# A change to a kernel

A Trainium2 kernel in raw Bass. Each change is traced through the code before it is run; then its result is given, and at the end why.

## The inputs

From the reference program:

~~~python
kernel_name = 'mk_adj_ffn_d1_adj_r2_1a12fd'
~~~

The reference program's inputs, by name, type and shape:

~~~text
x: float32 [1354, 256]
adj: int32 [1354, 1354]
L0_gnn_W_self: float32 [256, 256]
L0_gnn_b_self: float32 [256]
L0_gnn_W_nb: float32 [256, 256]
L0_gnn_b_nb: float32 [256]
L0_gnn_W_comb: float32 [512, 256]
L0_gnn_b_comb: float32 [256]
L0_ffn_positions: float32 [128, 256]
L0_ffn_scales: float32 [128]
L0_ffn_value_weight: float32 [128, 256, 256]
L0_ffn_out_W: float32 [256, 256]
L0_ffn_out_b: float32 [256]
~~~

## The kernel

This version passes the check below. Parts that the changes do not touch are left out, as marked.

~~~python
from contextlib import ExitStack
import concourse.bass as bass
from concourse import mybir
F32 = mybir.dt.float32
F32R = mybir.dt.float32r
BF16 = mybir.dt.bfloat16
I32 = mybir.dt.int32
ALU = mybir.AluOpType
ACT = mybir.ActivationFunctionType
P = 128
EPS = 1e-5
SOFTEN = 0.1
LOWEST = -3.0e38
PAIR = 2
PLAIN = 3
SETS = 4
ADJ_RING = 3
WARMING = (4, 2, 3)
REST_LOADS = 3
EARLY_RESIDUALS = 8
SPLIT_CROSS = 9
SOFTENED = (9, 10)
GROUP = 4
MASKS_MADE_AT = (6, 8, 12, 12)
MASKS_AT = (8, 10)
WEIGHED = (3, 4, 5, 6, 0, 7, 8, 1, 9, 10, 2)
A11, A12, A21, A22, S1, S2, S3, S4 = range(8)
B11, B12, B21, B22, T1, T2, T3, T4 = range(8)
PRODUCTS = ((A12, B21), (S4, B22), (A11, B11), (S1, T1), (S2, T2), (A22, T4), (S3, T3))
FRONT = 5
RAMP = ((0, 0), (1, 0), (0, 1), (1, 1), (2, 0), (3, 0), (2, 1), (3, 1))
def gnn_ffn(nc, x, adj, W_self, b_self, W_nb, b_nb, W_comb, b_comb,
            positions, scales, value_weight, out_W, out_b, out):
    T, D = x.shape
    N = value_weight.shape[0]
    K = D // P
    TILES = -(-T // P)
    FULL = T // P
    TAIL = T - FULL * P
    LAST = TILES - 1
    CHUNKS = N // PAIR
    FINAL = CHUNKS - 1
    assert D == 2 * P and N == P and TAIL and TILES == PLAIN + 2 * SETS and CHUNKS % 2 == 0
    def rows(t):
        return P if t < FULL else TAIL
    def tiles_of(q):
        return PLAIN + 2 * q, PLAIN + 2 * q + 1
    x_v = x[0:FULL * P, :].rearrange("(t p) d -> p t d", p=P)
    V_v = value_weight.rearrange("n (p k) e -> p n (k e)", k=K)
    ctx = ExitStack()
    with ctx:
        def sb(name, shape, dt=F32):
            return ctx.enter_context(nc.sbuf_tensor(name, shape, dt))
        def sem(name):
            return ctx.enter_context(nc.semaphore(name))
        x_sb = sb("x_sb", [P, TILES, D])
        normed = sb("normed", [P, TILES, D])
        skip = sb("skip", [P, TILES, D])
        PLAIN_AT = SETS * 8 * P
        t_hi = sb("t_hi", [P, PLAIN_AT + PLAIN * D], F32R)
        t_lo = sb("t_lo", [P, PLAIN_AT + PLAIN * D], F32R)
        y_hi = sb("y_hi", [P, TILES, D + 2], F32R)
        y_lo = sb("y_lo", [P, TILES, D], F32R)
        adj_sb = sb("adj_sb", [P, ADJ_RING, T], I32)
        mask = sb("mask", [P, 2, TILES * P], BF16)
        maskT = sb("maskT", [P, 2, TILES, P], F32R)
        attn = sb("attn", [P, TILES, N])
        attn_cur = sb("attn_cur", [P, 2, TILES, PAIR])
        v_raw = sb("v_raw", [P, 2, PAIR, K * D])
        v_mix = sb("v_mix", [P, 4, PAIR, P])
        v_hi0 = sb("v_hi0", [P, 8, PAIR, P], F32R)
        v_lo0 = sb("v_lo0", [P, 8, PAIR, P], F32R)
        early = sb("early", [P, 12 * D])
        w_self = early[:, 0:2 * D].rearrange("p (k d) -> p k d", k=K)
        w_nb = early[:, 2 * D:4 * D].rearrange("p (k d) -> p k d", k=K)
        w_comb = early[:, 4 * D:8 * D].rearrange("p (w k d) -> p w k d", w=2, k=K)
        wT = early[:, 8 * D:12 * D].rearrange("p (w o k d) -> p w o k d", w=2, o=K, k=K)
        plain_acc = early[:, 0:PLAIN * PAIR * D].rearrange("p (t n d) -> p t n d", t=PLAIN, n=PAIR)
        xs = early[:, 6 * D:10 * D].rearrange("p (t k c) -> p t k c", t=4, k=K)
        s_mix = early[:, 10 * D:12 * D].rearrange("p (b c) -> p b c", b=4)
        w_out = sb("w_out", [P, K, D])
        pos = sb("pos", [P, D])
        b_cols = sb("b_cols", [P, 2, K])
        b_comb_bc = sb("b_comb_bc", [P, D])
        b_out_bc = sb("b_out_bc", [P, D])
        scales_bc = sb("scales_bc", [P, N])
        w12_hi = sb("w12_hi", [P, K, 2 * D], F32R)
        w12_lo = sb("w12_lo", [P, K, 2 * D], F32R)
        woT = sb("woT", [P, K, D])
        posT = sb("posT", [P, K, N])
        posT_sq = sb("posT_sq", [P, K, N])
        posT_hi = sb("posT_hi", [P, K, N], F32R)
        posT_lo = sb("posT_lo", [P, K, N], F32R)
        SHARE = 32
        pos_norm = sb("pos_norm", [2 * SHARE, N], F32R)
        shares = sb("shares", [2 * SHARE, P], F32R)
        bias_bc = sb("bias_bc", [P, D])
        b_rep = sb("b_rep", [P, 2, K, P])
        ident = sb("ident", [P, P])
        ident16 = sb("ident16", [P, P], BF16)
        ones = sb("ones", [P, P])
        eps = sb("eps", [P, 1])
        stats = sb("stats", [P, TILES, 6])
        mv = sb("mv", [P, TILES, 2])
# ... lines 105 to 112 left out
        oT = sb("oT", [P, 3, K, P])
        flat = lambda tensor: tensor[:].rearrange("p t d -> p (t d)")
        xT_hi = t_hi[:, 0:K * T].rearrange("p (k t) -> p k t", k=K)
        xT_lo = t_lo[:, 0:K * T].rearrange("p (k t) -> p k t", k=K)
# ... lines 117 to 121 left out
        result = [b_rep[:, 0].rearrange("p k c -> p (k c)"), b_rep[:, 1].rearrange("p k c -> p (k c)"), bias_bc[:],
                  b_comb_bc[:]]
        RESULTS = len(result)
        ps = ctx.enter_context(nc.psum_tensor("ps", [P, 8 * 512], F32))
        bank = [ps[:, 512 * i:512 * (i + 1)] for i in range(8)]
        w_self_in = sem("w_self_in")
        w_nb_in = sem("w_nb_in")
        w_comb_in = [sem("w_comb_in0"), sem("w_comb_in1")]
        pos_in = sem("pos_in")
        b_cols_in = sem("b_cols_in")
        b_comb_in = sem("b_comb_in")
        x_in = [sem(f"x_in{g}") for g in range(3)]
        rest_in = sem("rest_in")
        adj_in = [sem(f"adj_in{r}") for r in range(ADJ_RING)]
        v_in = [sem(f"v_in{b}") for b in range(2)]
        consts_made = sem("consts_made")
        consts_step = sem("consts_step")
        bias_spread = sem("bias_spread")
        pos_hi_made = sem("pos_hi_made")
        pos_lo_made = sem("pos_lo_made")
        shares_made = sem("shares_made")
        weights_turned = sem("weights_turned")
        weights_act = sem("weights_act")
        weights_dve = sem("weights_dve")
        weights_mult = sem("weights_mult")
        dve_step = sem("dve_step")
        pool_step = sem("pool_step")
        moments1 = sem("moments1")
        std1 = sem("std1")
        scale1 = sem("scale1")
        norm1 = sem("norm1")
        turned1 = sem("turned1")
        xT1_hi = sem("xT1_hi")
        xT1_lo = sem("xT1_lo")
        proj = sem("proj")
        y_hi_made = sem("y_hi_made")
        y_made = sem("y_made")
        mask_made = sem("mask_made")
        mask_turned = sem("mask_turned")
        maskT_made = sem("maskT_made")
        agg = sem("agg")
        agg_read = sem("agg_read")
        moments2 = sem("moments2")
        std2 = sem("std2")
        scale2 = sem("scale2")
        norm2 = sem("norm2")
        turned2 = sem("turned2")
        xs_made = sem("xs_made")
        xT2_hi = sem("xT2_hi")
        xT2_lo = sem("xT2_lo")
        s_mixed = sem("s_mixed")
        s_hi_made = sem("s_hi_made")
        pair_made = sem("pair_made")
        cross = sem("cross")
        dist2 = sem("dist2")
        rooted = sem("rooted")
        dist = sem("dist")
        inter = sem("inter")
        negated = sem("negated")
        exped = sem("exped")
        total_inv = sem("total_inv")
        attn_made = sem("attn_made")
        z_norm_made = sem("z_norm_made")
        residual_made = sem("residual_made")
        v_mixed = sem("v_mixed")
        v_hi_raw = sem("v_hi_raw")
        v_hi_mix = sem("v_hi_mix")
        v_made = sem("v_made")
        attn_cur_made = sem("attn_cur_made")
        set_done = sem("set_done")
        set_half = sem("set_half")
        set_rear = sem("set_rear")
        set_added = sem("set_added")
        plain_done = sem("plain_done")
        plain_scaled = sem("plain_scaled")
        plain_added = sem("plain_added")
        sum_pool = sem("sum_pool")
        sum_dve = sem("sum_dve")
        o_turned = sem("o_turned")
        oT_made = sem("oT_made")
        o_mult = sem("o_mult")
        result_made = sem("result_made")
        stored = [sem(f"stored{r}") for r in range(RESULTS)]
        block = ctx.enter_context(nc.Block())
        def tok(t):
            return slice(t * P, t * P + rows(t))
        wT_bank = [bank[3], bank[4]]
        w12_bank = [bank[2], bank[7]]
        bias_bank = bank[5]
        pos_bank, out_w_bank = bank[6], bank[6]
        mask_banks = (bank[3], bank[4])
        turn1_bank = [bank[0], bank[1]]
        proj_bank = [bank[2], bank[7], bank[5], bank[6]]
        agg_bank = [bank[0], bank[1]]
        turn2_bank = [bank[2] if t % 2 == 0 else bank[7] for t in range(TILES)]
        CROSS = K * P
        plain_bank = bank[7]
        groups = [slice(0, GROUP), slice(GROUP, 2 * GROUP), slice(2 * GROUP, TILES)]
        def block_at(q, j):
            at = j * 2 * P if q % 2 else 14 * P + (6 - j) * 2 * P
            return ps[:, at:at + 2 * P]
        def five_at(q, h, e, r):
            at = (0, 4 * P)[h] if q % 2 else (18 * P, 14 * P)[h]
            return ps[0:r, at:at + 10 * P].rearrange("p (b n c) -> p b n c", b=FRONT, n=PAIR)[:, :, e]
        FIRST = [{0: 4, 1: 3, 2: 2, 3: 1, 4: 0}, {0: 0, 1: 1, 2: 2, 3: 3, 4: 4}]
        SECOND = [{2: 4, 3: 3, 4: 2, 5: 1, 6: 0}, {2: 0, 3: 1, 4: 2, 5: 3, 6: 4}]
        def t_block(q, b):
            at = (q * 8 + b) * P
            return slice(at, at + P)
        def t_plain(t, k):
            at = PLAIN_AT + t * D + k * P
            return slice(at, at + P)
        def t_tile(t):
            at = PLAIN_AT + t * D if t < PLAIN else ((t - PLAIN) // 2 * 8 + (t - PLAIN) % 2 * 2) * P
            return slice(at, at + D)
        halves = lambda ap, r: ap[:, 0:K * P].rearrange("p (k c) -> p k c", k=K)[:, :, 0:r]
        def pair_sum(q, h):
            at = FIRST[q % 2] if h == 0 else SECOND[q % 2]
            a = set_acc[q][h]
            return (a[:, at[0]], a[:, at[1]]) if h == 0 else (a[:, at[2]], a[:, at[3]])
        def plain_sum(t):
            return plain_acc[:, t, 0, 0:P], plain_acc[:, t, 0, P:D]
        ENDS = [(0, plain_sum(0)), (3, pair_sum(0, 0)), (4, pair_sum(0, 1)),
                (1, plain_sum(1)), (5, pair_sum(1, 0)), (6, pair_sum(1, 1)),
                (2, plain_sum(2)), (7, pair_sum(2, 0)), (8, pair_sum(2, 1)),
                (9, pair_sum(3, 0)), (10, pair_sum(3, 1))]
        POOL_SUMS = 7
        end_bank = [bank[4], bank[5], bank[6], plain_bank]
        ENDING = len(end_bank)
        @block.sync
        def _(sp):
            for dst, src, signal in (
                    (x_sb[:, groups[0]], x_v[:, groups[0]], x_in[0]),
                    (x_sb[:, groups[1]], x_v[:, groups[1]], x_in[1]),
                    (b_cols[:, 0], b_self.rearrange("(p k) -> p k", k=K), b_cols_in),
                    (b_cols[:, 1], b_nb.rearrange("(p k) -> p k", k=K), b_cols_in),
                    (pos[:], positions, pos_in),
                    (b_comb_bc[:], b_comb.partition_broadcast(P), b_comb_in),
                    (x_sb[:, 2 * GROUP:FULL], x_v[:, 2 * GROUP:], x_in[2]),
                    (x_sb[0:TAIL, FULL, :], x[FULL * P:T, :], x_in[2])):
                sp.dma_start(dst, src).then_inc(signal, 16)
            for i in range(TILES):
                if i >= ADJ_RING:
                    sp.wait_ge(mask_made, i - ADJ_RING + 1)
                sp.dma_start(adj_sb[0:rows(i), i % ADJ_RING, :], adj[tok(i), :]).then_inc(adj_in[i % ADJ_RING], 16)
                if i < 2:
                    sp.dma_start(v_raw[:, i], V_v[:, i * PAIR:(i + 1) * PAIR]).then_inc(v_in[i], 16)
                if i == 1:
                    sp.dma_start(w_out[:], out_W.rearrange("(b p) d -> p b d", p=P)).then_inc(rest_in, 16)
                    sp.dma_start(b_out_bc[:], out_b.partition_broadcast(P)).then_inc(rest_in, 16)
                    sp.dma_start(scales_bc[:], scales.partition_broadcast(P)).then_inc(rest_in, 16)
            with nc.Fori(0, CHUNKS // 2 - 1, engines=[mybir.EngineType.SP]) as i:
                for b in range(2):
                    sp.wait_ge(v_made, i * 2 + (b + 1))
                    sp.dma_start(v_raw[:, b], V_v[:, bass.ds(i * (2 * PAIR) + (2 + b) * PAIR, PAIR)])\
                      .then_inc(v_in[b], 16)
            for j, (t, _) in enumerate(ENDS):
                sp.wait_ge(result_made, j + 1)
                sp.dma_start(out[tok(t), :], result[j % RESULTS][0:rows(t)]).then_inc(stored[j % RESULTS], 16)
            for r in range(RESULTS):
                sp.wait_ge(stored[r], 16 * len(range(r, TILES, RESULTS)))
        @block.gpsimd
        def _(pool):
            steps = [0]
            def then(ins):
                steps[0] += 1
                ins.then_inc(pool_step, 1)
                pool.wait_ge(pool_step, steps[0])
            nc.gpsimd.memset(ident[:], 0.0).then_inc(consts_step, 1)
            nc.gpsimd.memset(ident16[:], 0.0).then_inc(consts_step, 1)
            nc.gpsimd.memset(ones[:], 1.0).then_inc(consts_made, 1)
            nc.gpsimd.memset(eps[:], EPS).then_inc(consts_made, 1)
            nc.gpsimd.memset(mv[:, LAST], 0.0).then_inc(consts_made, 1)
            for n, m in enumerate((ident, ident16)):
                pool.wait_ge(consts_step, n + 1)
                nc.gpsimd.affine_select(out=m[:], in_=m[:], compare_op=ALU.not_equal, fill=1.0, base=0,
                                        pattern=[[-1, P]], channel_multiplier=1).then_inc(consts_made, 1)
            nc.gpsimd.memset(mask[:, :, T:], 0.0).then_inc(consts_made, 1)
            nc.gpsimd.memset(attn[:, LAST, :], 0.0).then_inc(consts_made, 1)
            nc.gpsimd.memset(normed[:, LAST, :], 0.0).then_inc(consts_step, 1)
            nc.gpsimd.memset(y_hi[:, :, D:D + 1].bitcast(F32), 1.0).then_inc(consts_made, 1)
            nc.gpsimd.memset(y_hi[:, :, D + 1:D + 2].bitcast(F32), 0.0).then_inc(consts_made, 1)
            nc.gpsimd.memset(shares[:].bitcast(F32), 1.0 / SHARE).then_inc(shares_made, 1)
            for t in range(TILES):
                r = rows(t)
                pool.wait_ge(scale1, min(t // GROUP, 2) + 1)
                if t == LAST:
                    pool.wait_ge(consts_step, 3)
                nc.gpsimd.tensor_scalar(normed[0:r, t], x_sb[0:r, t], rstd[0:r, t:t + 1], shift[0:r, t:t + 1],
                                        ALU.mult, ALU.add).then_inc(norm1, 1)
            raw_block = lambda b, j: v_raw[:, b, :, j * P:(j + 1) * P]
            def mix_experts(c):
                b = c % 2
                if c:
                    pool.wait_ge(v_made, c)
                nc.gpsimd.tensor_tensor(v_mix[:, 2], raw_block(b, B22), raw_block(b, B12), ALU.subtract)
                then(nc.gpsimd.tensor_tensor(v_mix[:, 0], raw_block(b, B12), raw_block(b, B11), ALU.subtract))
                then(nc.gpsimd.tensor_tensor(v_mix[:, 1], raw_block(b, B22), v_mix[:, 0], ALU.subtract))
                nc.gpsimd.tensor_tensor(v_mix[:, 3], v_mix[:, 1], raw_block(b, B21), ALU.subtract).then_inc(v_mixed, 1)
            def low_raw(b, parts=1):
                for n in range(parts):
                    e = slice(n * PAIR // parts, (n + 1) * PAIR // parts)
                    nc.gpsimd.tensor_tensor(v_lo[b][:, 0:4, e].rearrange("p j n c -> p n j c"),
                                            v_raw[:, b, e].rearrange("p n (j c) -> p n j c", j=4),
                                            v_hi[b][:, 0:4, e].bitcast(F32).rearrange("p j n c -> p n j c"),
                                            ALU.subtract)
            def low_mix(b, parts=1):
                for n in range(parts):
                    at, hi = slice(n * 4 // parts, (n + 1) * 4 // parts), slice(4 + n * 4 // parts, 4 + (n + 1) * 4 // parts)
                    last = nc.gpsimd.tensor_tensor(v_lo[b][:, hi], v_mix[:, at], v_hi[b][:, hi].bitcast(F32), ALU.subtract)
                last.then_inc(v_made, 1)
            def add_plain(t):
                return nc.gpsimd.tensor_tensor(plain_acc[:, t], plain_acc[:, t], scaled[t], ALU.add)
            def mix_tokens(q):
                t1, t2 = tiles_of(q)
                pool.wait_ge(xs_made, t2 + 1)
                if q >= 1:
                    pool.wait_ge(pair_made, q)
                a1, a2 = xs[:, t1 % 4], xs[:, t2 % 4]
                nc.gpsimd.tensor_tensor(s_mix[:, 2], a1[:, 0], a2[:, 0], ALU.subtract)
                then(nc.gpsimd.tensor_tensor(s_mix[:, 0], a2[:, 0], a2[:, 1], ALU.add))
                then(nc.gpsimd.tensor_tensor(s_mix[:, 1], s_mix[:, 0], a1[:, 0], ALU.subtract))
                nc.gpsimd.tensor_tensor(s_mix[:, 3], a1[:, 1], s_mix[:, 1], ALU.subtract).then_inc(s_mixed, 1)
            def low_tokens(q):
                pool.wait_ge(s_hi_made, q + 1)
                at = slice((q * 8 + 4) * P, (q * 8 + 8) * P)
                nc.gpsimd.tensor_tensor(t_lo[:, at], s_mix.rearrange("p b c -> p (b c)"), t_hi[:, at].bitcast(F32),
                                        ALU.subtract).then_inc(pair_made, 1)
            def low_turned(t):
                pool.wait_ge(xT2_hi, t + 1)
                nc.gpsimd.tensor_tensor(t_lo[:, t_tile(t)], xs[:, t % 4].rearrange("p k c -> p (k c)"),
                                        t_hi[:, t_tile(t)].bitcast(F32), ALU.subtract).then_inc(xT2_lo, 1)
            def residual(t):
                r = rows(t)
                pool.wait_ge(norm2, t + 1)
                nc.gpsimd.tensor_tensor(x_sb[0:r, t], x_sb[0:r, t], b_out_bc[0:r, :], ALU.add)\
                  .then_inc(residual_made, 1)
# ... lines 359 to 442 left out
            def end_plain(t):
                pool.wait_ge(plain_scaled, FINAL * PLAIN + t + 1)
                pool.wait_ge(plain_added, (FINAL - 2) * PLAIN + t + 1)
                then(add_plain(t))
                nc.gpsimd.tensor_tensor(plain_acc[:, t, 0], plain_acc[:, t, 0], plain_acc[:, t, 1], ALU.add)\
                  .then_inc(sum_pool, 1)
# ... lines 449 to 468 left out
        def _(act):
            def deviations(g):
                act.wait_ge(moments1, groups[g].stop)
                nc.scalar.activation(std[:, groups[g]], mv[:, groups[g], 1], ACT.Sqrt, bias=eps[:]).then_inc(std1, 1)
            def high_raw(b):
                nc.scalar.activation(v_hi[b][:, 0:4].rearrange("p j n c -> p n j c"),
                                     v_raw[:, b].rearrange("p n (j c) -> p n j c", j=4), ACT.Copy).then_inc(v_hi_raw, 1)
            def high_mix(b):
                nc.scalar.activation(v_hi[b][:, 4:8], v_mix[:], ACT.Copy).then_inc(v_hi_mix, 1)
            act.dma_start(w_self, W_self.rearrange("(p k) o -> p k o", k=K)).then_inc(w_self_in, 16)
            act.dma_start(w_nb, W_nb.rearrange("(p k) o -> p k o", k=K)).then_inc(w_nb_in, 16)
            for w in range(2):
                act.dma_start(w_comb[:, w], W_comb[w * D:(w + 1) * D, :].rearrange("(p k) o -> p k o", k=K))\
                   .then_inc(w_comb_in[w], 16)
            act.wait_ge(consts_made, 3)
            nc.scalar.activation(total[:, 0:1], eps[:], ACT.Sqrt)
            for w in range(2):
                act.wait_ge(weights_turned, w + 1)
                nc.scalar.activation(wT[:, w], wT_bank[w].rearrange("p (o k d) -> p o k d", o=K, k=K), ACT.Copy)\
                  .then_inc(weights_act, 1)
            deviations(0)
            for w in range(2):
                act.wait_ge(weights_mult, w + 1)
                nc.scalar.activation(w12_hi[:, :, w * D:(w + 1) * D],
                                     w12_bank[w].rearrange("p (k n) -> p k n", k=K), ACT.Copy)\
                  .then_inc(weights_act, 1)
            def high_tokens1(t):
                act.wait_ge(turned1, t + 1)
                nc.scalar.activation(xT_hi[:, :, tok(t)], halves(turn1_bank[t % 2], rows(t)), ACT.Copy)\
                  .then_inc(xT1_hi, 1)
            deviations(1)
            for t in range(2):
                high_tokens1(t)
            act.wait_ge(weights_turned, 3)
            pos_ps = pos_bank[:, 0:K * N].rearrange("p (k n) -> p k n", k=K)
            nc.scalar.activation(posT_sq[:], pos_ps, ACT.Square, scale=D ** -0.5).then_inc(weights_act, 1)
            nc.scalar.activation(posT[:], pos_ps, ACT.Copy, scale=-2.0 / D).then_inc(weights_act, 1)
            def evacuate_mask(i):
                act.wait_ge(mask_turned, i + 1)
                if i >= 2:
                    act.wait_ge(agg, i - 1)
                r = rows(i)
                for b, first, count in ((mask_banks[0], 0, 8), (mask_banks[1], 8, TILES - 8)):
                    src = b.bitcast(BF16).rearrange("p (j c) -> p j c", c=P)[:, 0:count, 0:r]
                    nc.scalar.activation(maskT[:, i % 2, first:first + count, 0:r], src, ACT.Copy)\
                      .then_inc(maskT_made, 1)
            for t in range(2, TILES + 2):
                if t < TILES:
                    high_tokens1(t)
                if t == 4:
                    deviations(2)
                u = t - 2
                r = rows(u)
                act.wait_ge(proj, u + 1)
                nc.scalar.activation(y_hi[0:r, u, 0:D], proj_bank[u % 4][0:r, D:2 * D], ACT.Copy)\
                  .then_inc(y_hi_made, 1)
                if t in MASKS_AT:
                    evacuate_mask(MASKS_AT.index(t))
                if t == 5:
                    act.wait_ge(weights_act, 6)
                    nc.scalar.activation(posT_hi[:], posT[:], ACT.Copy).then_inc(pos_hi_made, 1)
                if t == 7:
                    act.wait_ge(v_in[0], 16)
                    high_raw(0)
                if t == 11:
                    act.wait_ge(v_mixed, 1)
                    high_mix(0)
            def turned_tokens(t):
                act.wait_ge(turned2, t + 1)
                if t >= 4:
                    act.wait_ge(cross, t - 3)
                    act.wait_ge(xT2_lo, t - 3)
                if t - 4 >= PLAIN:
                    act.wait_ge(s_mixed, (t - 4 - PLAIN) // 2 + 1)
                src = turn2_bank[t][:, 0:K * P]
                nc.scalar.activation(xs[:, t % 4], src.rearrange("p (k c) -> p k c", k=K), ACT.Copy)\
                  .then_inc(xs_made, 1)
                nc.scalar.activation(t_hi[:, t_tile(t)], src, ACT.Copy).then_inc(xT2_hi, 1)
            def high_mixed_tokens(q):
                act.wait_ge(s_mixed, q + 1)
                nc.scalar.activation(t_hi[:, (q * 8 + 4) * P:(q * 8 + 8) * P], s_mix.rearrange("p b c -> p (b c)"),
                                     ACT.Copy).then_inc(s_hi_made, 1)
            def distances(t):
# ... lines 552 to 558 left out
                if t in SOFTENED:
                    root.then_inc(rooted, 1)
                    act.wait_ge(rooted, SOFTENED.index(t) + 1)
                    nc.scalar.activation(attn[0:r, t], attn[0:r, t], ACT.Copy, bias=SOFTEN).then_inc(dist, 1)
                else:
                    root.then_inc(dist, 1)
            def negate(a, b):
                r = rows(b - 1)
                act.wait_ge(inter, b)
                nc.scalar.activation(neg_max[0:r, a:b], peak[0:r, a:b], ACT.Copy, scale=-1.0).then_inc(negated, 1)
                act.wait_ge(negated, (5, 9, 10, 11).index(b) + 1)
            def exponents(a, b):
                negate(a, b)
                for t in range(a, b):
                    exponent(t)
            def exponent(t):
                r = rows(t)
                nc.scalar.activation(attn[0:r, t], attn[0:r, t], ACT.Exp, bias=neg_max[0:r, t:t + 1],
                                     accum_out=total[0:r, t:t + 1]).then_inc(exped, 1)
            def weights(t):
                r = rows(t)
                act.wait_ge(total_inv, t + 1)
                nc.scalar.activation(attn[0:r, t], attn[0:r, t], ACT.Copy, scale=total[0:r, t:t + 1])\
                  .then_inc(attn_made, 1)
            def scale_plain(to, t, cols):
                src = plain_bank.rearrange("p (j n c) -> p n j c", j=2, n=PAIR)
                for e in range(PAIR):
                    last = nc.scalar.activation(to[:, e].rearrange("p (j c) -> p j c", j=2), src[:, e], ACT.Copy,
                                                scale=cols(e))
                last.then_inc(plain_scaled, 1)
            def first_plain(t):
                act.wait_ge(plain_done, t + 1)
                act.wait_ge(attn_made, WEIGHED.index(t) + 1)
                scale_plain(plain_acc[:, t], t, lambda e: attn[:, t, e:e + 1])
            for s in range(TILES):
                r = rows(s)
                def deviation():
                    act.wait_ge(moments2, s + 1)
                    nc.scalar.activation(std[0:r, s:s + 1], mv[0:r, s, 1:2], ACT.Sqrt, bias=eps[0:r]).then_inc(std2, 1)
                def norm():
                    act.wait_ge(scale2, s + 1)
                    nc.scalar.activation(normed[0:r, s], x_sb[0:r, s], ACT.Identity, scale=rstd[0:r, s:s + 1],
                                         bias=shift[0:r, s:s + 1]).then_inc(norm2, 1)
# ... lines 602 to 654 left out
            def current(b, at):
                nc.scalar.activation(attn_cur[:, b], attn[:, :, at], ACT.Copy).then_inc(attn_cur_made, 1)
# ... lines 657 to 659 left out
            act.wait_ge(v_in[0], 32)
            act.wait_ge(set_done, RAMP.index((3, 0)) + 1)
            high_raw(0)
            act.wait_ge(v_mixed, 3)
# ... lines 664 to 720 left out
        def _(dve):
            steps = [0]
            def then(ins):
                steps[0] += 1
                ins.then_inc(dve_step, 1)
                dve.wait_ge(dve_step, steps[0])
            def moments(g):
                for t in range(TILES)[groups[g]]:
                    r = rows(t)
                    last = nc.vector.bn_stats(stats[0:r, t], x_sb[0:r, t])
                then(last)
                for t in range(TILES)[groups[g]]:
                    r = rows(t)
                    nc.vector.bn_aggr(mv[0:r, t], stats[0:r, t]).then_inc(moments1, 1)
            def scaling(g):
                dve.wait_ge(std1, g + 1)
                then(nc.vector.reciprocal(rstd[:, groups[g]], std[:, groups[g]]))
                nc.vector.scalar_tensor_tensor(shift[:, groups[g]], mv[:, groups[g], 0], -1.0, rstd[:, groups[g]],
                                               ALU.mult, ALU.mult).then_inc(scale1, 1)
            dve.wait_ge(x_in[0], 16)
            moments(0)
            scaling(0)
            dve.wait_ge(b_cols_in, 32)
            dve.wait_ge(consts_made, 3)
            for w in range(2):
                for k in range(K):
                    nc.vector.tensor_scalar(b_rep[:, w, k], ones[:], b_cols[:, w, k:k + 1], None, ALU.mult)\
                      .then_inc(bias_spread, 1)
            dve.wait_ge(x_in[1], 16)
            moments(1)
            for w in range(2):
                dve.wait_ge(weights_act, 3 + w)
                nc.vector.tensor_tensor(w12_lo[:, :, w * D:(w + 1) * D],
                                        w12_bank[w].rearrange("p (k n) -> p k n", k=K),
                                        w12_hi[:, :, w * D:(w + 1) * D].bitcast(F32), ALU.subtract)\
                  .then_inc(weights_dve, 1)
            def low_tokens1(t):
                dve.wait_ge(xT1_hi, t + 1)
                nc.vector.tensor_tensor(xT_lo[:, :, tok(t)], halves(turn1_bank[t % 2], rows(t)),
                                        xT_hi[:, :, tok(t)].bitcast(F32), ALU.subtract).then_inc(xT1_lo, 1)
            for t in range(2):
                low_tokens1(t)
            scaling(1)
            dve.wait_ge(weights_mult, 3)
            dve.wait_ge(b_comb_in, 16)
            then(nc.vector.tensor_tensor(bias_bc[:], bias_bank[:, 0:D], b_comb_bc[:], ALU.add))
            def make_mask(i):
                dve.wait_ge(adj_in[i % ADJ_RING], 16 * (i // ADJ_RING + 1))
                if i >= 2:
                    dve.wait_ge(mask_turned, i - 1)
                r = rows(i)
                nc.vector.tensor_scalar(mask[0:r, i % 2, 0:T], adj_sb[0:r, i % ADJ_RING, :], 0.0, None, ALU.is_gt)\
                  .then_inc(mask_made, 1)
            for t in range(2, TILES + 2):
                if t < TILES:
                    low_tokens1(t)
                if t == 4:
                    scaling(2)
                u = t - 2
                r = rows(u)
                dve.wait_ge(y_hi_made, u + 1)
                nc.vector.tensor_tensor(y_lo[0:r, u], proj_bank[u % 4][0:r, D:2 * D],
                                        y_hi[0:r, u, 0:D].bitcast(F32), ALU.subtract)
                nc.vector.tensor_tensor(skip[0:r, u], proj_bank[u % 4][0:r, 0:D], bias_bc[0:r, :], ALU.add)\
                  .then_inc(y_made, 1)
                if t == 3:
                    dve.wait_ge(x_in[2], 32)
                    moments(2)
                for i in range(len(MASKS_MADE_AT)):
                    if MASKS_MADE_AT[i] == t:
                        make_mask(i)
            def add_five(q, h, e, scalar, clear):
                t = tiles_of(q)[h]
                r = rows(t)
                a = set_acc[q][h][0:r]
                if clear:
                    return nc.vector.tensor_scalar(a, five_at(q, h, e, r), scalar(r, t, e), None, ALU.mult)
                return nc.vector.scalar_tensor_tensor(a, five_at(q, h, e, r), scalar(r, t, e), a, ALU.mult, ALU.add)
            def add_set(q, n, scalar, clear=False):
                dve.wait_ge(set_done, n + 1)
                add_five(q, 1, 0, scalar, clear).then_inc(set_half, 1)
                add_five(q, 0, 0, scalar, clear).then_inc(set_half, 1)
                dve.wait_ge(set_half, n * 2 + 1)
                add_five(q, 1, 1, scalar, False).then_inc(set_rear, 1)
                dve.wait_ge(set_half, n * 2 + 2)
                add_five(q, 0, 1, scalar, False).then_inc(set_added, 1)
            def ramp_set(n):
                q, c = RAMP[n]
                dve.wait_ge(attn_made, max(WEIGHED.index(t) for t in tiles_of(q)) + 1)
                add_set(q, n, lambda r, t, e: attn[0:r, t, c * PAIR + e:c * PAIR + e + 1], clear=(c == 0))
            def invert_total(t):
                r = rows(t)
                dve.wait_ge(exped, t + 1)
                nc.vector.reciprocal(total[0:r, t:t + 1], total[0:r, t:t + 1]).then_inc(total_inv, 1)
            def interactions(t):
                r = rows(t)
                dve.wait_ge(dist, t + 1)
                if t not in SOFTENED:
                    then(nc.vector.tensor_scalar(attn[0:r, t], attn[0:r, t], SOFTEN, None, ALU.add))
                then(nc.vector.reciprocal(attn[0:r, t], attn[0:r, t]))
                nc.vector.tensor_tensor_reduce(out=attn[0:r, t], in0=attn[0:r, t], in1=scales_bc[0:r, :], scale=1.0,
                                               scalar=LOWEST, op0=ALU.mult, op1=ALU.max,
                                               accum_out=peak[0:r, t:t + 1]).then_inc(inter, 1)
# ... lines 824 to 887 left out
            def finish(j):
                t = ENDS[j][0]
                r = rows(t)
                dve.wait_ge(o_mult, j + 1)
                dve.wait_ge(residual_made, t + 1)
                if j >= RESULTS:
                    dve.wait_ge(stored[j % RESULTS], 16 * (j // RESULTS))
                nc.vector.tensor_tensor(result[j % RESULTS][0:r], end_bank[j % ENDING][0:r, D:2 * D], x_sb[0:r, t], ALU.add)\
                  .then_inc(result_made, 1)
# ... lines 897 to 905 left out
            for j in range(5, TILES):
                finish(j)
        @block.tensor
        def _(pe):
            pe.wait_ge(consts_made, 4)
            def warm(count):
                for _ in range(count):
                    nc.tensor.matmul(pos_bank[:, 0:P], ones[:], ones[:], start=True, stop=True)
            warm(WARMING[0])
            for w, (src, arrived) in enumerate(((w_self, w_self_in), (w_nb, w_nb_in))):
                pe.wait_ge(arrived, 16)
                for ko in range(K):
                    for kd in range(K):
                        at = (ko * K + kd) * P
                        last = nc.tensor.transpose(wT_bank[w][:, at:at + P], src[:, kd, ko::K], ident[:])
                last.then_inc(weights_turned, 1)
                warm(WARMING[w + 1])
            for w in range(2):
                pe.wait_ge(w_comb_in[w], 16)
                pe.wait_ge(weights_act, w + 1)
                for kd in range(K):
                    for ko in range(K):
                        last = nc.tensor.matmul(w12_bank[w][:, kd * D:(kd + 1) * D], wT[:, w, ko, kd],
                                                w_comb[:, w, ko], start=(ko == 0), stop=(ko == K - 1))
                last.then_inc(weights_mult, 1)
            def turn_tokens(t, r, dst, signal):
                for k in range(K):
                    last = nc.tensor.transpose(dst[:, k * P:k * P + r], normed[0:r, t, k::K], ident[0:r, 0:r])
                last.then_inc(signal, 1)
            for t in range(2):
                pe.wait_ge(norm1, t + 1)
                turn_tokens(t, rows(t), turn1_bank[t], turned1)
            pe.wait_ge(bias_spread, 2 * K)
            for w in range(2):
                for k in range(K):
                    last = nc.tensor.matmul(bias_bank[:, 0:D], b_rep[:, w, k], w_comb[:, w, k],
                                            start=(w == k == 0), stop=(w == 1 and k == K - 1))
            last.then_inc(weights_mult, 1)
            pe.wait_ge(pos_in, 16)
            for k in range(K):
                last = nc.tensor.transpose(pos_bank[:, k * N:(k + 1) * N], pos[:, k::K], ident[:])
            last.then_inc(weights_turned, 1)
            def turn_mask(i):
                r = rows(i)
                pe.wait_ge(mask_made, i + 1)
                if i >= 1:
                    pe.wait_ge(maskT_made, 2 * i)
                for j in range(TILES):
                    dst = mask_banks[j // 8].bitcast(BF16)
                    at = (j % 8) * P
                    last = nc.tensor.transpose(dst[:, at:at + r], mask[0:r, i % 2, j * P:(j + 1) * P],
                                               ident16[0:r, 0:r])
                last.then_inc(mask_turned, 1)
            for t in range(2, TILES + 2):
                u = t - 2
                r = rows(u)
                if u < 2:
                    pe.wait_ge(weights_dve, 2)
                elif u == 2:
                    pe.wait_ge(dve_step, 5)
                elif u == 3:
                    pe.wait_ge(weights_act, 6)
                else:
                    pe.wait_ge(y_made, u - 3)
                pe.wait_ge(xT1_lo, u + 1)
                for k in range(K):
                    dst, hi, lo = proj_bank[u % 4][0:r, :], xT_hi[:, k, tok(u)], xT_lo[:, k, tok(u)]
                    nc.tensor.matmul(dst, hi, w12_hi[:, k], start=(k == 0), stop=False)
                    nc.tensor.matmul(dst, hi, w12_lo[:, k], start=False, stop=False)
                    last = nc.tensor.matmul(dst, lo, w12_hi[:, k], start=False, stop=(k == K - 1))
                last.then_inc(proj, 1)
                if t < TILES:
                    pe.wait_ge(norm1, t + 1)
                    pe.wait_ge(xT1_lo, t - 1)
                    turn_tokens(t, rows(t), turn1_bank[t % 2], turned1)
                if t in MASKS_AT:
                    turn_mask(MASKS_AT.index(t))
            def cross_products(t):
                r = rows(t)
                pe.wait_ge(xT2_hi, t + 1)
                dst = turn2_bank[t][0:r, CROSS:CROSS + N]
                nc.tensor.matmul(dst, shares[:, 0:r], pos_norm[:], start=True, stop=False)
                if t < SPLIT_CROSS:
                    pe.wait_ge(xT2_lo, t + 1)
                for k in range(K):
                    if t < SPLIT_CROSS:
                        at = slice(t_tile(t).start + k * P, t_tile(t).start + k * P + r)
                        nc.tensor.matmul(dst, t_hi[:, at], posT_hi[:, k], start=False, stop=False)
                        nc.tensor.matmul(dst, t_hi[:, at], posT_lo[:, k], start=False, stop=False)
                        last = nc.tensor.matmul(dst, t_lo[:, at], posT_hi[:, k], start=False, stop=(k == K - 1))
                    else:
                        last = nc.tensor.matmul(dst, xs[:, t % 4, k, 0:r], posT[:, k], start=False, stop=(k == K - 1))
                last.then_inc(cross, 1)
            def turn_tile(t):
                pe.wait_ge(norm2, t + 1)
                if t >= 2:
                    pe.wait_ge(dist2, t - 1)
                turn_tokens(t, P, turn2_bank[t], turned2)
            def plain_products(t, b, ks=range(K), dst=plain_bank):
                for k in ks:
                    hi, lo = t_hi[:, t_plain(t, k)], t_lo[:, t_plain(t, k)]
                    vh = v_hi[b][:, 2 * k:2 * k + 2].rearrange("p j n c -> p (j n c)")
                    vl = v_lo[b][:, 2 * k:2 * k + 2].rearrange("p j n c -> p (j n c)")
                    nc.tensor.matmul(dst, hi, vh, start=(k == 0), stop=False)
                    nc.tensor.matmul(dst, hi, vl, start=False, stop=False)
                    last = nc.tensor.matmul(dst, lo, vh, start=False, stop=(k == K - 1))
                if k == K - 1:
                    last.then_inc(plain_done, 1)
            def set_products(q, b, added, js=range(len(PRODUCTS))):
                if added is not None and 0 in js:
                    pe.wait_ge(set_added, added - 1)
                for j in js:
                    a, v = PRODUCTS[j]
                    if j == len(PRODUCTS) - 1 and added is not None:
                        pe.wait_ge(set_rear, added)
                    hi, lo = t_hi[:, t_block(q, a)], t_lo[:, t_block(q, a)]
                    vh = v_hi[b][:, v].rearrange("p n c -> p (n c)")
                    vl = v_lo[b][:, v].rearrange("p n c -> p (n c)")
                    dst = block_at(q, j)
                    nc.tensor.matmul(dst, hi, vh, start=True, stop=False)
                    nc.tensor.matmul(dst, hi, vl, start=False, stop=False)
                    last = nc.tensor.matmul(dst, lo, vh, start=False, stop=True)
                if len(PRODUCTS) - 1 in js:
                    last.then_inc(set_done, 1)
            def first_set():
                pe.wait_ge(v_made, 1)
                pe.wait_ge(pair_made, 1)
                pe.wait_ge(xT2_lo, tiles_of(0)[1] + 1)
                pe.wait_ge(weights_act, 7)
                set_products(0, 0, None, range(0, 4))
                pe.wait_ge(maskT_made, 2 * TILES)
                set_products(0, 0, None, range(4, 7))
            pe.wait_ge(shares_made, 1)
            pe.wait_ge(pos_lo_made, 1)
            for s in range(TILES):
                r = rows(s)
                pe.wait_ge(maskT_made, 2 * (s + 1))
                if s == 0:
                    pe.wait_ge(xT1_lo, TILES)
                elif s >= 2:
                    pe.wait_ge(agg_read, s - 1)
                for j in range(TILES):
                    c = rows(j)
                    if s == 0:
                        pe.wait_ge(y_made, j + 1)
                    nc.tensor.matmul(agg_bank[s % 2][0:r, 0:D + 2], maskT[0:c, s % 2, j, 0:r], y_hi[0:c, j],
                                     start=(j == 0), stop=False)
                    last = nc.tensor.matmul(agg_bank[s % 2][0:r, 0:D], maskT[0:c, s % 2, j, 0:r], y_lo[0:c, j],
                                            start=False, stop=(j == LAST))
                last.then_inc(agg, 1)
                if s == 9:
                    first_set()
                if s >= 2:
                    if s == 2:
                        pe.wait_ge(weights_dve, 3)
                    cross_products(s - 2)
                if s + 2 < TILES:
                    turn_mask(s + 2)
                if s == 0:
                    for k in range(K):
                        last = nc.tensor.matmul(pos_bank[:, 0:N], ones[:], posT_sq[:, k],
                                                start=(k == 0), stop=(k == K - 1))
                    last.then_inc(weights_mult, 1)
                if s >= 1:
                    turn_tile(s - 1)
                if s == 1:
                    pe.wait_ge(rest_in, 16 * REST_LOADS)
                    pe.wait_ge(weights_dve, 3)
                    for k in range(K):
                        for b in range(K):
                            at = (k * K + b) * P
                            last = nc.tensor.transpose(out_w_bank[:, at:at + P], w_out[:, b, k * P:(k + 1) * P], ident[:])
                    last.then_inc(weights_turned, 1)
            def ramp_set(n, t=None, b=0):
                q, c = RAMP[n]
                pe.wait_ge(v_made, c + 1)
                pe.wait_ge(pair_made, q + 1)
                pe.wait_ge(xT2_lo, tiles_of(q)[1] + 1)
                set_products(q, c, n, range(0, 6))
                if t is not None:
                    pe.wait_ge(plain_scaled, b * PLAIN + t)
                    plain_products(t, b)
                set_products(q, c, n, range(6, 7))
            pe.wait_ge(v_made, 1)
            pe.wait_ge(pair_made, 2)
            pe.wait_ge(xT2_lo, tiles_of(1)[1] + 1)
            pe.wait_ge(agg_read, TILES)
            set_products(1, 0, None, range(0, 4))
            cross_products(9)
            turn_tile(LAST)
            cross_products(LAST)
            pe.wait_ge(dist2, TILES)
            set_products(1, 0, 1, range(4, 7))
            plain_products(0, 0)
            ramp_set(2, 1, 0)
            ramp_set(3)
# ... lines 1102 to 1106 left out
            def chunk_products(b, made, sets, plains):
                pe.wait_ge(v_made, made)
                for q in range(SETS):
                    set_products(q, b, sets + q)
                    if q < PLAIN:
                        pe.wait_ge(plain_scaled, plains + q)
                    if q < PLAIN - 1:
                        plain_products(q, b)
                    else:
                        plain_products(PLAIN - 1, b, (q - PLAIN + 1,))
# ... lines 1117 to 1121 left out
            def turn_sums(j):
# ... lines 1123 to 1134 left out
                for k in range(K):
                    last = nc.tensor.transpose(end_bank[j % ENDING][:, k * P:k * P + r], sums[k][0:r], ident[0:r, 0:r])
                last.then_inc(o_turned, 1)
            def project_out(j):
                r = rows(ENDS[j][0])
                pe.wait_ge(oT_made, j + 1)
                for k in range(K):
                    last = nc.tensor.matmul(end_bank[j % ENDING][0:r, D:2 * D], oT[:, j % 3, k, 0:r], woT[:, k],
                                            start=(k == 0), stop=(k == K - 1))
                last.then_inc(o_mult, 1)
# ... lines 1145 to 1150 left out
_INS = ['x', 'adj', 'L0_gnn_W_self', 'L0_gnn_b_self', 'L0_gnn_W_nb', 'L0_gnn_b_nb', 'L0_gnn_W_comb', 'L0_gnn_b_comb',
        'L0_ffn_positions', 'L0_ffn_scales', 'L0_ffn_value_weight', 'L0_ffn_out_W', 'L0_ffn_out_b']
def kernel(**inputs):
# ... lines 1154 to 1159 left out
    for name in _INS:
        a = _np.ascontiguousarray(inputs[name])
        arrays[f"in_{name}_dram"] = a
        args.append(nc.dram_tensor(f"in_{name}_dram", a.shape, _mybir.dt.from_np(a.dtype), kind="ExternalInput").ap())
    shape = tuple(inputs['x'].shape)
    args.append(nc.dram_tensor("out_0_dram", shape, _mybir.dt.float32, kind="ExternalOutput").ap())
# ... lines 1166 to 1169 left out
~~~

## The check

Each version is built for the chip and then run in the instruction-level simulator with its race detector on. The run must end, and the outputs must be finite and agree with the reference within bounds. A version can fail by a data race, a semaphore race, a deadlock, NaN or inf, wrong values, a read of memory that it has not written, or a refusal by the build. The simulator fills memory that was never written with NaN and refuses most reads of bytes that still belong to an earlier tile. The race detector takes semaphore waits and drains, with what follows from them, as order. Queue order serves between TensorE's matmuls and transposes, except in the row-tile case below; on another engine it does not order a compute instruction's write after an earlier compute instruction's read, whatever the distance. It also counts as data races, when nothing orders them, two engines on one PSUM bank and 32-partition quadrant, reads included; two matmuls from different row tiles of one tiling mode into one bank and quadrant; and two Pool instructions in which different Q7 cores both read or both write the same 16 partitions, the cores being counted from each operand's start partition. A wait on an engine's compute instruction covers its earlier compute instructions. Most reads of SBUF or PSUM bytes last written under another tensor's name are refused, padding included.

## Change 1, to the kernel above

~~~diff
--- before.py
+++ after.py
@@ -63,6 +63,7 @@
         y_lo = sb("y_lo", [P, TILES, D], F32R)
         adj_sb = sb("adj_sb", [P, ADJ_RING, T], I32)
         mask = sb("mask", [P, 2, TILES * P], BF16)
+        mask_dma = sb("mask_dma", [P, 2, TILES * P], BF16)
         maskT = sb("maskT", [P, 2, TILES, P], F32R)
         attn = sb("attn", [P, TILES, N])
         attn_cur = sb("attn_cur", [P, 2, TILES, PAIR])
@@ -209,7 +210,6 @@
         w12_bank = [bank[2], bank[7]]
         bias_bank = bank[5]
         pos_bank, out_w_bank = bank[6], bank[6]
-        mask_banks = (bank[3], bank[4])
         turn1_bank = [bank[0], bank[1]]
         proj_bank = [bank[2], bank[7], bank[5], bank[6]]
         agg_bank = [bank[0], bank[1]]
@@ -260,16 +260,25 @@
                     (x_sb[:, 2 * GROUP:FULL], x_v[:, 2 * GROUP:], x_in[2]),
                     (x_sb[0:TAIL, FULL, :], x[FULL * P:T, :], x_in[2])):
                 sp.dma_start(dst, src).then_inc(signal, 16)
-            for i in range(TILES):
-                if i >= ADJ_RING:
-                    sp.wait_ge(mask_made, i - ADJ_RING + 1)
+            def load_adjacency(i):
                 sp.dma_start(adj_sb[0:rows(i), i % ADJ_RING, :], adj[tok(i), :]).then_inc(adj_in[i % ADJ_RING], 16)
+            for i in range(ADJ_RING):
+                load_adjacency(i)
                 if i < 2:
                     sp.dma_start(v_raw[:, i], V_v[:, i * PAIR:(i + 1) * PAIR]).then_inc(v_in[i], 16)
                 if i == 1:
                     sp.dma_start(w_out[:], out_W.rearrange("(b p) d -> p b d", p=P)).then_inc(rest_in, 16)
                     sp.dma_start(b_out_bc[:], out_b.partition_broadcast(P)).then_inc(rest_in, 16)
                     sp.dma_start(scales_bc[:], scales.partition_broadcast(P)).then_inc(rest_in, 16)
+            for i in range(TILES):
+                sp.wait_ge(mask_made, i + 1)
+                if i + ADJ_RING < TILES:
+                    load_adjacency(i + ADJ_RING)
+                if i >= 2:
+                    sp.wait_ge(maskT_made, 2 * (i - 1))
+                for j in range(TILES):
+                    sp.dma_start_transpose(mask_dma[:, i % 2, j * P:(j + 1) * P], mask[:, i % 2, j * P:(j + 1) * P])\
+                      .then_inc(mask_turned, 16)
             with nc.Fori(0, CHUNKS // 2 - 1, engines=[mybir.EngineType.SP]) as i:
                 for b in range(2):
                     sp.wait_ge(v_made, i * 2 + (b + 1))
@@ -504,12 +513,12 @@
             nc.scalar.activation(posT_sq[:], pos_ps, ACT.Square, scale=D ** -0.5).then_inc(weights_act, 1)
             nc.scalar.activation(posT[:], pos_ps, ACT.Copy, scale=-2.0 / D).then_inc(weights_act, 1)
             def evacuate_mask(i):
-                act.wait_ge(mask_turned, i + 1)
+                act.wait_ge(mask_turned, 16 * TILES * (i + 1))
                 if i >= 2:
                     act.wait_ge(agg, i - 1)
                 r = rows(i)
-                for b, first, count in ((mask_banks[0], 0, 8), (mask_banks[1], 8, TILES - 8)):
-                    src = b.bitcast(BF16).rearrange("p (j c) -> p j c", c=P)[:, 0:count, 0:r]
+                for first, count in ((0, 8), (8, TILES - 8)):
+                    src = mask_dma[:, i % 2].rearrange("p (j c) -> p j c", c=P)[:, first:first + count, 0:r]
                     nc.scalar.activation(maskT[:, i % 2, first:first + count, 0:r], src, ACT.Copy)\
                       .then_inc(maskT_made, 1)
             for t in range(2, TILES + 2):
@@ -767,7 +776,7 @@
             def make_mask(i):
                 dve.wait_ge(adj_in[i % ADJ_RING], 16 * (i // ADJ_RING + 1))
                 if i >= 2:
-                    dve.wait_ge(mask_turned, i - 1)
+                    dve.wait_ge(mask_turned, 16 * TILES * (i - 1))
                 r = rows(i)
                 nc.vector.tensor_scalar(mask[0:r, i % 2, 0:T], adj_sb[0:r, i % ADJ_RING, :], 0.0, None, ALU.is_gt)\
                   .then_inc(mask_made, 1)
@@ -945,17 +954,6 @@
             for k in range(K):
                 last = nc.tensor.transpose(pos_bank[:, k * N:(k + 1) * N], pos[:, k::K], ident[:])
             last.then_inc(weights_turned, 1)
-            def turn_mask(i):
-                r = rows(i)
-                pe.wait_ge(mask_made, i + 1)
-                if i >= 1:
-                    pe.wait_ge(maskT_made, 2 * i)
-                for j in range(TILES):
-                    dst = mask_banks[j // 8].bitcast(BF16)
-                    at = (j % 8) * P
-                    last = nc.tensor.transpose(dst[:, at:at + r], mask[0:r, i % 2, j * P:(j + 1) * P],
-                                               ident16[0:r, 0:r])
-                last.then_inc(mask_turned, 1)
             for t in range(2, TILES + 2):
                 u = t - 2
                 r = rows(u)
@@ -978,8 +976,6 @@
                     pe.wait_ge(norm1, t + 1)
                     pe.wait_ge(xT1_lo, t - 1)
                     turn_tokens(t, rows(t), turn1_bank[t % 2], turned1)
-                if t in MASKS_AT:
-                    turn_mask(MASKS_AT.index(t))
             def cross_products(t):
                 r = rows(t)
                 pe.wait_ge(xT2_hi, t + 1)
@@ -1059,8 +1055,6 @@
                     if s == 2:
                         pe.wait_ge(weights_dve, 3)
                     cross_products(s - 2)
-                if s + 2 < TILES:
-                    turn_mask(s + 2)
                 if s == 0:
                     for k in range(K):
                         last = nc.tensor.matmul(pos_bank[:, 0:N], ones[:], posT_sq[:, k],
~~~

### Trace

1. The hunks, in order.
- Buffers: `mask_dma` [P, 2, 11*P] BF16 is added, 5632 bytes per partition.
- Names: `mask_banks` (banks 3 and 4) is removed.
- SP: adjacency loads become a prologue of 3. A loop over 11 tiles then waits on `mask_made` and `maskT_made`, and issues 11 DMA transposes per tile, each adding 16 to `mask_turned`.
- ACT: `evacuate_mask` waits for 176*(i+1) and reads `mask_dma` in place of PSUM.
- DVE: `make_mask` waits for 176*(i-1).
- PE: `turn_mask` and its two call sites are removed.

2. Operands of the transpose. Each is a 128 by 128 block of a 2-byte dtype, SBUF to SBUF, issued from SP. The Trainium skill's DMA page asks for HWDGE, an SBUF destination, 2-byte elements, a partition count that is a multiple of 16, and 32-byte alignment. Block offsets are j*256 bytes and the slot offset is 2816 bytes, both multiples of 32. The base address depends on the allocator: `y_hi` takes 11352 bytes, which is 24 mod 32, so alignment depends on padding that is not printed. This stays a small doubt about the build.

3. Space. The printed tensors without `adj_sb`, in bytes:
- x_sb, normed, skip 33792; t_hi and t_lo 38912; y_hi 11352; y_lo 11264
- mask 5632; maskT 11264; attn 5632; attn_cur 176
- v_raw 8192; v_mix 4096; v_hi0 and v_lo0 16384; early 12288
- w_out 2048; pos 1024; b_cols 16; b_comb_bc and b_out_bc 2048; scales_bc 512
- w12 8192; woT 2048; the four posT 4096; pos_norm and shares 1024; bias_bc 1024; b_rep 2048
- ident, ident16, ones 1280; eps, stats, mv 356; oT 3072

The sum is 187772. `adj_sb` is 12*T with T between 1281 and 1407, so 15372 to 16884. With `mask_dma` the total is 208776 to 210288 against about 208 KiB. Between about 2,500 and 4,100 bytes remain for lines 105 to 112, which are left out. Small statistics such as `rstd` take 44 bytes each and fit. The total cannot be closed, and nothing printed shows an overflow.

4. Are all bytes read by the transposes written? Block j=10 reads columns from T on, which come from Pool's `memset(mask[:, :, T:], 0.0)`. SP waits only for `mask_made`. DVE reaches `make_mask(0)` at t=6, after waits on `xT1_hi`; ACT reached that through `turned1`, and PE through `norm1`, which Pool increments after the memset. The chain orders the memset before SP's read. For i=10 only TAIL rows are new; the other rows of slot 0 hold tile 8. They become columns at or above r, which `[:, first:first + count, 0:r]` never reads. Both questions are closed by those lines.

5. Reuse of `mask_dma`. The transposes of tile i overwrite slot i%2, read by `evacuate_mask(i-2)`. SP waits `maskT_made >= 2*(i-1)`: for i=2 the value is 2, both halves of tile 0; for i=10 it is 18, both halves of tile 8. ACT is the only incrementer of `maskT_made`, so this reuse is ordered.

6. Could the waits form a cycle?
- Tile 0: mask at DVE t=6, transposes, evacuation at ACT t=8.
- Tile 1: mask at t=8, transposes need no `maskT_made`, evacuation at t=10.
- Tile 2: mask at t=12 needs 176; transposes need `maskT_made` 2; evacuation needs `agg` 1.
- Tile 10: mask needs 1584; transposes need 18.

The V reloads now stand behind this loop on SP. `first_set`, at s=9, needs only `v_made` 1, fed by the prologue load `v_in[0]` 16. The aggregation does not need the later reloads on the printed lines. No cycle appears.

7. PE's removed waits. `turn_mask` waited on `mask_made` and `maskT_made`. The aggregation still waits `maskT_made >= 2*(s+1)`. `first_set` retains its wait for 22 before j=4, whose region starts at 18P, in bank 4. ACT no longer reads banks 3 and 4 for masks, so that wait is merely stronger than needed. `ident16` loses its reader, harmlessly.

8. What does `mask_turned` count? All 11 transposes of every tile post to one semaphore. The total after tile i is 176*(i+1). Formerly PE incremented it once per tile in order; now separate DMAs do. The DMA page states that completion is not FIFO per issuing engine, and that two DMAs in flight sharing a semaphore let a later one's early increments fill an earlier one's count. The question is whether tile 1's transposes can be in flight before tile 0's have all finished.

9. Tile 0 and tile 1 by hand. SP passes `mask_made >= 1` and issues 11 transposes. Its next waits are `mask_made >= 2` only, because `if i >= 2` skips the `maskT_made` wait at i=1. DVE makes mask 1 at t=8 and `if i >= 2` skips its `mask_turned` wait too. DVE's path to t=8 goes through `y_hi_made >= 7`. ACT increments that value at its own t=8 before calling `evacuate_mask(0)`, so ACT's wait on 176 does not stand in the way. Nothing therefore makes tile 1's transposes wait for tile 0's.

10. The consequence. ACT's `wait_ge(mask_turned, 176)` can be met with, say, 170 increments of tile 0 and 6 of tile 1, with a block of `mask_dma[:, 0]` still unlanded. DVE's `wait_ge(mask_turned, 176)` before overwriting mask slot 0 for tile 2 has the same weakness against SP's reads.

11. A middle tile. At i=5 SP requires `maskT_made` 8, meaning tile 3 was evacuated, while tile 4's transposes may still run. Tile 5's increments can then help meet ACT's wait for 880, the target of tile 4. Only the final value 1936 is unambiguous. The kernel's other DMA semaphores avoid this: `adj_in` is one per ring slot, and `x_in[2]` is awaited only at its full 32.

12. Weighing. The semaphore fault at ACT's wait for 176 is structural and is met first, at the first mask. The resulting data races on `mask_dma` and `mask` follow from it. Base alignment and unseen space are the build's residual risks. Values would be right if the DMAs happened to finish in order. The forecast is a semaphore race on `mask_turned`.

Verdict before the run: it fails with a semaphore race (chance of passing: 8 in 100).

### Result

The version failed with a semaphore race.

~~~text
SemaphoreRace: Activation (I-676) waits for semaphore $139 mask_turned >= 176, which can be met by SP (I-70) (incremented it to 16), SP (I-71) (incremented it to 32), SP (I-72) (incremented it to 48), SP (I-73) (incremented it to 64), SP (I-74) (incremented it to 80), SP (I-75) (incremented it to 96), SP (I-76) (incremented it to 112), SP (I-77) (incremented it to 128), SP (I-78) (incremented it to 144), SP (I-79) (incremented it to 160), SP (I-80) (incremented it to 176) and also by SP (I-71) (incremented it to 32), SP (I-72) (incremented it to 48), SP (I-73) (incremented it to 64), SP (I-74) (incremented it to 80), SP (I-75) (incremented it to 96), SP (I-76) (incremented it to 112), SP (I-77) (incremented it to 128), SP (I-78) (incremented it to 144), SP (I-79) (incremented it to 160), SP (I-80) (incremented it to 176), SP (I-83) (incremented it to 192): on hardware the wait may pass a
~~~

## Trying a fix

Step 10, prepared by steps 8 and 9, found this: the Activation wait for `mask_turned` at 176 can be met by I-83, a transpose of tile 1, in place of SP's I-70. Each mask slot needs its own semaphore, in all three uses, DVE's wait included.

~~~diff
--- before.py
+++ after.py
@@ -159,5 +159,5 @@
         y_made = sem("y_made")
         mask_made = sem("mask_made")
-        mask_turned = sem("mask_turned")
+        mask_turned = [sem(f"mask_turned{b}") for b in range(2)]
         maskT_made = sem("maskT_made")
         agg = sem("agg")
@@ -279,5 +279,5 @@
                 for j in range(TILES):
                     sp.dma_start_transpose(mask_dma[:, i % 2, j * P:(j + 1) * P], mask[:, i % 2, j * P:(j + 1) * P])\
-                      .then_inc(mask_turned, 16)
+                      .then_inc(mask_turned[i % 2], 16)
             with nc.Fori(0, CHUNKS // 2 - 1, engines=[mybir.EngineType.SP]) as i:
                 for b in range(2):
@@ -514,5 +514,5 @@
             nc.scalar.activation(posT[:], pos_ps, ACT.Copy, scale=-2.0 / D).then_inc(weights_act, 1)
             def evacuate_mask(i):
-                act.wait_ge(mask_turned, 16 * TILES * (i + 1))
+                act.wait_ge(mask_turned[i % 2], 16 * TILES * (i // 2 + 1))
                 if i >= 2:
                     act.wait_ge(agg, i - 1)
@@ -777,5 +777,5 @@
                 dve.wait_ge(adj_in[i % ADJ_RING], 16 * (i // ADJ_RING + 1))
                 if i >= 2:
-                    dve.wait_ge(mask_turned, 16 * TILES * (i - 1))
+                    dve.wait_ge(mask_turned[i % 2], 16 * TILES * (i // 2))
                 r = rows(i)
                 nc.vector.tensor_scalar(mask[0:r, i % 2, 0:T], adj_sb[0:r, i % ADJ_RING, :], 0.0, None, ALU.is_gt)\
~~~

Tile i + 2 reaches its slot's semaphore only after SP sees `maskT_made` at 2 * (i + 1), so after ACT's wait for tile i. DVE's wait precedes the `mask_made` that releases the same slot's next transposes. The targets 176 * (i // 2 + 1) and 176 * (i // 2) match the issues. One more semaphore is needed. What remains is a fault the first one hid, such as an order the removed PE waits gave to left-out lines; a pass is likely. Chance of passing: 82 in 100.

The patched version passed the check.

The pass confirms per-slot counts in all three uses, and the forecast held; the patched version was not run on a chip. It cures the fault and keeps the DMA transposes and the overlap of neighbouring tiles. "Each mask slot needs its own semaphore" is too strong: an SP wait for the preceding tile's full count would also serve, at the price of that overlap. The DVE hunk was not tested alone.

## Why change 1 failed

The Trainium skill's DMA page decides it: completion is not FIFO per issuing engine, and two DMAs in flight on one semaphore can fill each other's count. Before the change, TensorE's transposes ran in order and the last of a tile signalled once, so a cumulative count named its tile. By the same page a chip could read stale `mask_dma` blocks too; not run.

The trace in hindsight. The forecast was right, and steps 8 to 10 decided it. Two claims are false.

Step 10, "has the same weakness": DVE reaches `make_mask(2)` at t=12 after `y_hi_made` 11, which ACT increments after `evacuate_mask(1)` has waited for 352. By then all 22 transposes have landed. The first DVE wait that could be weak is the one for 528, in `make_mask(4)`, whose call is among the left-out lines.

Step 11, "Only the final value 1936 is unambiguous": 352 is unambiguous too, since mask 2 is made only after that wait.

The patched version's pass settles, for the build, the alignment doubt of step 2 and the space left open in step 3, which rested on left-out lines; it also bears out that step 6 found no cycle.

To carry over. When in-order engine work that signals one semaphore is replaced by DMAs, check whether the next batch can be issued before the previous batch's full count has been awaited. If it can, a cumulative wait for less than the total that can be in flight does not show which batch landed.
